# A change to a kernel

A Trainium2 kernel in Tile. Each change is traced through the code before it is run; then its result is given, and at the end why.

## The kernel

This version passes the check below.

~~~python
from contextlib import ExitStack
import concourse.bass as bass
import concourse.tile as tile
from concourse import mybir
from concourse.masks import make_identity
from concourse._compat import with_exitstack
F32 = mybir.dt.float32
F16 = mybir.dt.float16
I32 = mybir.dt.int32
AF = mybir.ActivationFunctionType
ALU = mybir.AluOpType
AX = mybir.AxisListType
ET = mybir.EngineType
PSUM = bass.MemoryType.PSUM
DRAM = bass.MemoryType.DRAM
CAP = 6
SX = 2.0 ** 11
SNUM = 2.0 ** -25
ONE = 2.0 ** 10
EPS_LN = 1e-5
EPS_DEN = 1e-6
FLT_EXP = 0x7F800000
PRODUCTS = ((0, 0), (0, 1), (1, 0))
@with_exitstack
def kernel_body(
    ctx: ExitStack,
    tc: tile.TileContext,
    x: bass.AP,
    w_attn: bass.AP,
    w_proj: bass.AP,
    gate_w: bass.AP,
    gate_b: bass.AP,
    expert_bias: bass.AP,
    w1: bass.AP,
    b1: bass.AP,
    w2: bass.AP,
    b2: bass.AP,
    out: bass.AP,
):
    nc = tc.nc
    B, T, D = x.shape
    E, _, FF = w1.shape
    P = 128
    N = B * T
    NT = N // P
    TB = T // P
    KD = D // P
    KF = FF // P
    NP = D // 32
    BLK = 2 * P
    NJ = E * CAP
    xf = x.rearrange("b t d -> (b t) d")
    of = out.rearrange("b t d -> (b t) d")
    cp = ctx.enter_context(tc.tile_pool(name="const", bufs=1))
    dp = ctx.enter_context(tc.tile_pool(name="dram", bufs=1, space=DRAM))
    pstack = ctx.enter_context(ExitStack())
    ps = pstack.enter_context(tc.tile_pool(name="ps", bufs=1, space=PSUM))
    def psum(tag, name, dt=F32):
        return ps.tile([P, 512 if dt == F32 else 1024], dt, tag=tag, name=name, bufs={"B": 2}.get(tag, 1))
    idf = cp.tile([P, P], F32, name="idf")
    make_identity(nc, idf)
    idh = cp.tile([P, P], F16, name="idh")
    nc.vector.tensor_copy(idh, idf)
    ones = cp.tile([P, P], F32, name="ones")
    nc.vector.memset(ones, 1.0)
    onesh = cp.tile([P, P], F16, name="onesh")
    nc.vector.memset(onesh, 1.0)
    trih = cp.tile([P, P], F16, name="trih")
    nc.gpsimd.affine_select(trih, onesh, [[1, P]], ALU.is_gt, 0.0, base=0, channel_multiplier=-1)
    cmask = cp.tile([P, NP, 64], F32, name="cmask")
    nc.vector.memset(cmask, SNUM)
    for h in range(2):
        nc.gpsimd.affine_select(
            cmask[64 * h : 64 * h + 64], cmask[64 * h : 64 * h + 64],
            [[0, NP], [1, 64]], ALU.is_ge, 0.0, base=0, channel_multiplier=-1,
        )
    smask = cp.tile([P, 2, NP, 17], F32, name="smask")
    nc.vector.memset(smask, SNUM)
    nc.gpsimd.affine_select(
        smask, smask, [[0, 2], [-16, NP], [0, 17]], ALU.is_ge, 0.0, base=0, channel_multiplier=1
    )
    nc.gpsimd.affine_select(
        smask, smask, [[0, 2], [16, NP], [0, 17]], ALU.is_ge, 0.0, base=15, channel_multiplier=-1
    )
    mhalf = cp.tile([P, 8], F32, name="mhalf")
    nc.vector.memset(mhalf, -0.5)
    def pow2_rsqrt(dst, src, n, pool, nm):
        r = pool.tile([P, n], F32, name=f"p2r_{nm}")
        nc.gpsimd.tensor_tensor(r, src, mhalf[:, 0:n], ALU.pow)
        nc.vector.tensor_scalar(dst.bitcast(I32), r.bitcast(I32), FLT_EXP, None, ALU.bitwise_and)
    wqk = [cp.tile([P, KD, 3, 2, P], F16, name=f"wqkv{h}") for h in range(2)]
    wpj = [cp.tile([P, 2, D], F16, name=f"wpj{h}") for h in range(2)]
    wga = [cp.tile([P, KD, E], F16, name=f"wga{h}") for h in range(2)]
    scl = cp.tile([P, 8], F32, name="scl")
    cqk = cp.tile([P, 2], F32, name="cqk")
    sqk = cp.tile([P, 2], F32, name="sqk")
    cpj = cp.tile([P, 1], F32, name="cpj")
    cga = cp.tile([P, 1], F32, name="cga")
    epsd = cp.tile([P, 1], F32, name="epsd")
    gbt = cp.tile([P, E], F32, name="gbt")
    with tc.tile_pool(name="winit", bufs=1) as wi:
        wr = wi.tile([P, 6, D], F32, name="wr")
        nc.scalar.dma_start(wr, w_attn.rearrange("(c p) i -> p c i", p=P))
        wpr = wi.tile([P, 2, D], F32, name="wpr")
        nc.scalar.dma_start(wpr, w_proj.rearrange("(c p) i -> p c i", p=P))
        wgr = wi.tile([E, D], F32, name="wgr")
        nc.scalar.dma_start(wgr, gate_w)
        gb1 = wi.tile([P, E], F32, name="gb1")
        nc.scalar.dma_start(gb1, gate_b.rearrange("(o e) -> o e", o=1).to_broadcast((P, E)))
        nc.scalar.dma_start(gbt, expert_bias.rearrange("(o e) -> o e", o=1).to_broadcast((P, E)))
        nc.vector.tensor_tensor(gbt, gbt, gb1, ALU.add)
        rn = wi.tile([P, 9], F32, name="rn")
        nc.vector.memset(rn, 0.0)
        junk = wi.tile([P, D], F32, name="junk")
        for c in range(6):
            nc.scalar.activation(junk, wr[:, c, :], AF.Square, accum_out=rn[:, c : c + 1])
        for c in range(2):
            nc.scalar.activation(junk, wpr[:, c, :], AF.Square, accum_out=rn[:, 6 + c : 7 + c])
        nc.scalar.activation(junk[:E], wgr, AF.Square, accum_out=rn[:E, 8:9])
        rm = wi.tile([P, 5], F32, name="rm")
        nc.vector.tensor_reduce(rm[:, 0:4], rn[:, 0:8].rearrange("p (a b) -> p a b", b=2), AX.X, ALU.max)
        nc.vector.tensor_copy(rm[:, 4:5], rn[:, 8:9])
        ra = wi.tile([P, 8], F32, name="ra")
        nc.gpsimd.partition_all_reduce(ra[:, 0:5], rm, P, bass.bass_isa.ReduceOp.max)
        nc.vector.tensor_scalar(ra[:, 0:5], ra[:, 0:5], 1e-30, None, ALU.add)
        nc.vector.tensor_scalar(ra[:, 5:7], ra[:, 0:2], 512.0, 2.0, ALU.mult, ALU.add)
        nc.vector.memset(ra[:, 7:8], 1.0)
        pw = wi.tile([P, 8], F32, name="pw")
        pow2_rsqrt(pw, ra, 8, wi, "att")
        nc.vector.tensor_scalar(scl[:, 0:5], pw[:, 0:5], 2.0 ** 15, None, ALU.mult)
        ci = wi.tile([P, 5], F32, name="ci")
        nc.vector.reciprocal(ci, scl[:, 0:5])
        nc.vector.tensor_scalar(cqk, ci[:, 0:2], 1.0 / SX, None, ALU.mult)
        nc.vector.tensor_scalar(cga, ci[:, 4:5], 1.0 / SX, None, ALU.mult)
        nc.vector.tensor_scalar(sqk, pw[:, 5:7], 2.0 ** 15, None, ALU.mult)
        nc.vector.scalar_tensor_tensor(cpj, ci[:, 2:3], 16.0, ci[:, 3:4], ALU.mult, ALU.mult)
        nc.vector.scalar_tensor_tensor(epsd, sqk[:, 0:1], EPS_DEN * SNUM * ONE, sqk[:, 1:2], ALU.mult, ALU.mult)
        def split(pt, shp, hi, lo, col):
            nc.scalar.activation(hi, shp(pt), AF.Copy, scale=scl[:, col : col + 1])
            t = wi.tile([P, D], F32, name="wsp", bufs=2)
            nc.vector.tensor_scalar(t, pt, scl[:, col : col + 1], None, ALU.mult)
            nc.vector.tensor_tensor(lo, shp(t), hi, ALU.subtract)
        for k in range(KD):
            for t3 in range(3):
                pt = psum("VKTY"[(3 * k + t3) % 4], "ptw")[:, :D]
                for c in range(2):
                    nc.tensor.transpose(pt[:, c * P : (c + 1) * P], wr[:, 2 * t3 + c, k * P : (k + 1) * P], idf)
                split(
                    pt,
                    lambda a: a.rearrange("i (p o d) -> i o p d", o=2, d=16),
                    wqk[0][:, k, t3].rearrange("i o (p d) -> i o p d", d=16),
                    wqk[1][:, k, t3].rearrange("i o (p d) -> i o p d", d=16),
                    t3,
                )
        wpp = wi.tile([P, 2, 2, P], F32, name="wpp")
        for o in range(2):
            nc.vector.tensor_copy(
                wpp[:, :, o, :].rearrange("r c (p d) -> r c p d", d=16),
                wpr.rearrange("r c (p o d) -> r c p o d", o=2, d=16)[:, :, :, o, :],
            )
        for o in range(2):
            pt = psum("VK"[o], "ptp")[:, :D]
            for c in range(2):
                nc.tensor.transpose(pt[:, c * P : (c + 1) * P], wpp[:, c, o, :], idf)
            split(pt, lambda a: a, wpj[0][:, o, :], wpj[1][:, o, :], 3)
        pt = psum("V", "ptg")[:, : KD * E]
        for k in range(KD):
            nc.tensor.transpose(pt[:, k * E : (k + 1) * E], wgr[:, k * P : (k + 1) * P], idf[:E, :E])
        split2 = wi.tile([P, KD * E], F32, name="wsg")
        nc.vector.tensor_scalar(split2, pt, scl[:, 4:5], None, ALU.mult)
        nc.vector.tensor_copy(wga[0].rearrange("p k e -> p (k e)"), split2)
        nc.vector.tensor_tensor(
            wga[1].rearrange("p k e -> p (k e)"), split2, wga[0].rearrange("p k e -> p (k e)"), ALU.subtract
        )
    xres = cp.tile([P, NT, D], F32, name="xres")
    NR = 16
    xT = cp.tile([P, 2 * KD, NR * P], F16, name="xT")
    def ring(t, n=1):
        return slice((t % NR) * P, (t % NR) * P + n * P)
    xn_d = dp.tile([N, 2 * D], F16, name="xn_d")
    lgs = cp.tile([P, NT, E], F32, name="lgs")
    ec = ctx.enter_context(tc.tile_pool(name="ec", bufs=1))
    wps = [ctx.enter_context(tc.tile_pool(name="ewa", bufs=1))]
    sp = ctx.enter_context(tc.tile_pool(name="est", bufs=3))
    lctx = ctx.enter_context(ExitStack())
    lp = lctx.enter_context(tc.tile_pool(name="ln", bufs=3))
    XL = 4
    def load_x(g):
        nc.sync.dma_start(
            xres[:, g * XL : (g + 1) * XL, :], xf[g * XL * P : (g + 1) * XL * P, :].rearrange("(t p) d -> p t d", p=P)
        )
    def ln_stats(t0, n):
        st = lp.tile([P, n, 6], F32, name="st")
        mv = lp.tile([P, n, 2], F32, name="mv")
        for j in range(n):
            nc.vector.bn_stats(st[:, j, :], xres[:, t0 + j, :])
            nc.vector.bn_aggr(mv[:, j, :], st[:, j, :])
        ve = lp.tile([P, n], F32, name="ve")
        nc.vector.tensor_scalar(ve, mv[:, :, 1], EPS_LN, None, ALU.add)
        r0 = lp.tile([P, n], F32, name="r0")
        nc.gpsimd.tensor_tensor(r0, ve, mhalf[:, :n], ALU.pow)
        q0 = lp.tile([P, n], F32, name="q0")
        nc.vector.tensor_tensor(q0, r0, r0, ALU.mult)
        nc.vector.tensor_tensor(q0, q0, ve, ALU.mult)
        nc.vector.tensor_scalar(q0, q0, -0.5 * SX, 1.5 * SX, ALU.mult, ALU.add)
        rs = lp.tile([P, n], F32, name="rs")
        nc.vector.tensor_tensor(rs, r0, q0, ALU.mult)
        return mv, rs
    def ln_tile(t, mu, rs):
        xs = lp.tile([P, D], F32, name="xs")
        nc.vector.tensor_scalar(xs, xres[:, t, :], mu, rs, ALU.subtract, ALU.mult)
        xh = lp.tile([P, 2, D], F16, name="xh")
        nc.gpsimd.tensor_scalar(xh[:, 0, :], xs, 1.0, 0.0, ALU.mult, ALU.add)
        nc.vector.tensor_tensor(xh[:, 1, :], xs, xh[:, 0, :], ALU.subtract)
        nc.sync.dma_start(xn_d[t * P : (t + 1) * P, :], xh.rearrange("p h d -> p (h d)"))
        pt = psum("K", f"ptx{t}", F16)[:, : 4 * P].rearrange("p (c t) -> p c t", c=4)
        for c in range(4):
            nc.tensor.transpose(pt[:, c, :], xh[:, c // 2, (c % 2) * P : (c % 2 + 1) * P], idh)
        nc.scalar.copy(xT[:, :, ring(t)], pt)
    def gate_tile(t):
        lg = psum("T", f"lg{t}")[:, :E]
        i = 0
        for hx, hw in PRODUCTS:
            for k in range(KD):
                nc.tensor.matmul(
                    lg, xT[:, 2 * hx + k, ring(t)], wga[hw][:, k, :], start=(i == 0), stop=(i == 5)
                )
                i += 1
        nc.vector.scalar_tensor_tensor(lgs[:, t, :], lg, cga, gbt, ALU.mult, ALU.add)
    def ln_gen():
        for g in range(NT // 4):
            mv, rs = ln_stats(4 * g, 4)
            for j in range(4):
                ln_tile(4 * g + j, mv[:, j, 0:1], rs[:, j : j + 1])
                if 4 * g + j >= 1:
                    gate_tile(4 * g + j - 1)
                yield
        gate_tile(NT - 1)
        yield
    gidx = cp.tile([P, NJ], I32, name="gidx")
    sidx = cp.tile([P, NJ], I32, name="sidx")
    cnt = cp.tile([P, E], I32, name="cnt")
    def route_gen(rp):
        iot = rp.tile([P, P], F32, name="iot")
        nc.gpsimd.iota(iot, [[1, P]], base=0, channel_multiplier=0, allow_small_or_imprecise_dtypes=True)
        pid1 = rp.tile([P, 1], F32, name="pid1")
        nc.gpsimd.iota(pid1, [[0, 1]], base=1, channel_multiplier=1, allow_small_or_imprecise_dtypes=True)
        tid = rp.tile([P, NT], F32, name="tid")
        nc.gpsimd.iota(tid, [[1, NT]], base=0, channel_multiplier=0, allow_small_or_imprecise_dtypes=True)
        rev = rp.tile([P, NT, E], F32, name="rev")
        nc.gpsimd.iota(rev, [[0, NT], [-1, E]], base=E, channel_multiplier=0, allow_small_or_imprecise_dtypes=True)
        yield
        mx = rp.tile([P, NT], F32, name="mx")
        nc.vector.tensor_reduce(mx, lgs, AX.X, ALU.max)
        eq = rp.tile([P, NT, E], F32, name="eq")
        nc.vector.tensor_tensor(eq, lgs, mx.unsqueeze(2).to_broadcast((P, NT, E)), ALU.is_equal)
        yield
        nc.vector.tensor_tensor(eq, eq, rev, ALU.mult)
        fm = rp.tile([P, NT], F32, name="fm")
        nc.vector.tensor_reduce(fm, eq, AX.X, ALU.max)
        oh = rp.tile([P, NT, E], F16, name="oh")
        nc.vector.tensor_tensor(oh, rev, fm.unsqueeze(2).to_broadcast((P, NT, E)), ALU.is_equal)
        yield
        ohf = oh.rearrange("p t e -> p (t e)")
        prk = psum("T", "prk")[:, : NT * E]
        nc.tensor.matmul(prk, trih, ohf, start=True, stop=True)
        rk = rp.tile([P, NT, E], F32, name="rk")
        nc.vector.tensor_copy(rk, prk.rearrange("p (t e) -> p t e", e=E))
        pct = psum("T", "pct")[:, : NT * E]
        nc.tensor.matmul(pct, onesh, ohf, start=True, stop=True)
        ca = rp.tile([P, NT, E], F32, name="ca")
        nc.vector.tensor_copy(ca, pct.rearrange("p (t e) -> p t e", e=E))
        yield
        src = ca
        step = 1
        while step < NT:
            dst = rp.tile([P, NT, E], F32, name="scan", bufs=2)
            nc.vector.tensor_copy(dst[:, :step, :], src[:, :step, :])
            nc.vector.tensor_tensor(dst[:, step:, :], src[:, step:, :], src[:, : NT - step, :], ALU.add)
            src = dst
            step *= 2
            yield
        nc.vector.tensor_copy(cnt, src[:, NT - 1, :])
        nc.vector.tensor_tensor(rk, rk, src, ALU.add)
        nc.vector.tensor_tensor(rk, rk, ca, ALU.subtract)
        yield
        nc.vector.tensor_tensor(rk, rk, oh, ALU.mult)
        rank = rp.tile([P, NT], F32, name="rank")
        nc.vector.tensor_reduce(rank, rk, AX.X, ALU.add)
        yield
        ri = rp.tile([P, NT], I32, name="ri")
        nc.vector.tensor_copy(ri, rank)
        rq = rp.tile([P, NT], I32, name="rq")
        nc.vector.tensor_scalar(rq, ri, 7, None, ALU.logical_shift_right)
        qf = rp.tile([P, NT], F32, name="qf")
        nc.vector.tensor_copy(qf, rq)
        rl = rp.tile([P, NT], F32, name="rl")
        nc.vector.scalar_tensor_tensor(rl, qf, -128.0, rank, ALU.mult, ALU.add)
        yield
        jt = rp.tile([P, NT], F32, name="jt")
        nc.vector.tensor_scalar(jt, fm, -float(CAP), float(E * CAP), ALU.mult, ALU.add)
        nc.vector.tensor_tensor(jt, jt, qf, ALU.add)
        big = rp.tile([P, NT], F32, name="big")
        nc.vector.tensor_scalar(big, qf, CAP - 0.5, 4096.0, ALU.is_gt, ALU.mult)
        nc.vector.tensor_tensor(jt, jt, big, ALU.add)
        yield
        pf = rp.tile([P, 2 * NJ], F32, name="pf")
        CH = 8
        for c in range(0, NT, CH):
            cc = slice(c, c + CH)
            bt = rp.tile([P, CH, 2, NJ], F16, name="bt", bufs=2)
            at = rp.tile([P, CH, P], F16, name="at", bufs=2)
            nc.vector.tensor_tensor(
                at, iot.unsqueeze(1).to_broadcast((P, CH, P)), rl[:, cc].unsqueeze(2).to_broadcast((P, CH, P)),
                ALU.is_equal,
            )
            yield
            nc.vector.tensor_tensor(
                bt[:, :, 1, :], iot[:, :NJ].unsqueeze(1).to_broadcast((P, CH, NJ)),
                jt[:, cc].unsqueeze(2).to_broadcast((P, CH, NJ)), ALU.is_equal,
            )
            nc.vector.tensor_scalar(bt[:, :, 0, :], bt[:, :, 1, :], pid1, None, ALU.mult)
            nc.vector.tensor_tensor(
                bt[:, :, 1, :], bt[:, :, 1, :], tid[:, cc].unsqueeze(2).to_broadcast((P, CH, NJ)), ALU.mult
            )
            yield
            pp = psum("T", "pp")[:, : 2 * NJ]
            for t in range(CH):
                nc.tensor.matmul(
                    pp, at[:, t, :], bt[:, t, :, :].rearrange("p a j -> p (a j)"), start=(t == 0), stop=(t == CH - 1)
                )
            if c == 0:
                nc.vector.tensor_copy(pf, pp)
            else:
                nc.vector.tensor_tensor(pf, pf, pp, ALU.add)
            yield
        tk = rp.tile([P, NJ], F32, name="tk")
        nc.vector.scalar_tensor_tensor(tk, pf[:, NJ:], 128.0, pf[:, :NJ], ALU.mult, ALU.add)
        g0 = rp.tile([P, NJ], F32, name="g0")
        nc.vector.tensor_scalar(g0, tk, -1.0, 0.0, ALU.add, ALU.max)
        nc.vector.tensor_copy(gidx, g0)
        nc.vector.tensor_scalar(g0, tk, 0.5, 2.0 * N, ALU.is_lt, ALU.mult)
        nc.vector.tensor_tensor(g0, g0, tk, ALU.add)
        nc.vector.tensor_scalar(g0, g0, -1.0, None, ALU.add)
        nc.vector.tensor_copy(sidx, g0)
        yield
    b1t = ec.tile([P, E, KF], F32, name="b1t")
    nsq = ec.tile([P, E, 8], F32, name="nsq")
    ecs = ec.tile([P, E, 8], F32, name="ecs")
    bst = ec.tile([P, E, KF], F32, name="bst")
    WC = KD * FF
    WQ = WC // 2
    experts = {}
    def bias_gen():
        b1r = ec.tile([KF * E, P], F32, name="b1r")
        nc.scalar.dma_start(b1r, b1.rearrange("e (c f) -> (e c) f", f=P))
        nc.gpsimd.memset(nsq, 0.0)
        yield
        pb = psum("T", "pb")[:, : E * KF]
        nc.tensor.transpose(pb, b1r, idf[: KF * E, : KF * E])
        nc.vector.tensor_copy(b1t.rearrange("p e c -> p (e c)"), pb)
        yield
    def expert_gen(e):
        wp = wps[e % len(wps)]
        wh = wp.tile([P, 2 * WC], F16, name="wh")
        wl = wp.tile([P, 2 * WC], F16, name="wl")
        junk = ec.tile([P, WQ], F16, name="junke")
        sc = ecs[:, e, 0:3]
        s12 = ec.tile([P, 2], F32, name=f"s12_{e}")
        nc.scalar.activation(junk[:, :KF], b1t[:, e, :], AF.Square, scale=0.125, accum_out=nsq[:, e, 4:5])
        for m in range(2):
            quarters = []
            for i in range(2 * m, 2 * m + 2):
                wq = sp.tile([P, WQ], F32, name="wq")
                if m == 0:
                    nc.sync.dma_start(wq, w1[e, i * P : (i + 1) * P, :])
                else:
                    h = (i - 2) * (KF // 2) * P
                    nc.sync.dma_start(
                        wq.rearrange("p (k d) -> p k d", d=D),
                        w2[e, h : h + (KF // 2) * P, :].rearrange("(k p) d -> p k d", p=P),
                    )
                quarters.append(wq)
            yield
            for i in range(2):
                nc.scalar.activation(junk, quarters[i], AF.Square, accum_out=nsq[:, e, 2 * m + i : 2 * m + i + 1])
                yield
            n2 = ec.tile([P, 1], F32, name=f"n2_{e}_{m}")
            nc.vector.tensor_tensor(n2, nsq[:, e, 2 * m : 2 * m + 1], nsq[:, e, 2 * m + 1 : 2 * m + 2], ALU.add)
            if m == 0:
                nc.vector.tensor_tensor(n2, n2, nsq[:, e, 4:5], ALU.add)
            pn = psum("T", f"pn{e}_{m}")[:, 0:1]
            nc.tensor.matmul(pn, ones, n2, start=True, stop=True)
            n3 = ec.tile([P, 1], F32, name=f"n3_{e}_{m}")
            nc.vector.tensor_scalar(n3, pn, 1e-30, None, ALU.add)
            yield
            pow2_rsqrt(s12[:, m : m + 1], n3, 1, ec, f"e{e}_{m}")
            nc.vector.tensor_scalar(sc[:, m : m + 1], s12[:, m : m + 1], 2.0 ** 14, None, ALU.mult)
            if m == 0:
                nc.vector.tensor_scalar(bst[:, e, :], b1t[:, e, :], s12[:, 0:1], 2.0 ** 10, ALU.mult, ALU.mult)
            else:
                nc.vector.scalar_tensor_tensor(sc[:, 2:3], s12[:, 0:1], 2.0 ** 24, s12[:, 1:2], ALU.mult, ALU.mult)
                nc.vector.reciprocal(sc[:, 2:3], sc[:, 2:3])
            yield
            for i in range(2):
                qs_ = slice((2 * m + i) * WQ, (2 * m + i + 1) * WQ)
                col = sc[:, m : m + 1]
                nc.scalar.activation(wh[:, qs_], quarters[i], AF.Copy, scale=col)
                nc.vector.scalar_tensor_tensor(wl[:, qs_], quarters[i], col, wh[:, qs_], ALU.mult, ALU.subtract)
                yield
        experts[e] = dict(
            w1=[w[:, :WC].rearrange("p (k f) -> p k f", k=KD) for w in (wh, wl)],
            w2=[w[:, WC:].rearrange("p (k d) -> p k d", k=KF) for w in (wh, wl)],
            bs=bst[:, e, :], c2=ecs[:, e, 2:3],
        )
    actx = ctx.enter_context(ExitStack())
    fp = actx.enter_context(tc.tile_pool(name="attf", bufs=2))
    hp = actx.enter_context(tc.tile_pool(name="atth", bufs=2))
    yp = actx.enter_context(tc.tile_pool(name="atty", bufs=2))
    one = actx.enter_context(tc.tile_pool(name="atto", bufs=1))
    NST = 2
    qst = [one.tile([112, NP, BLK], F16, name=f"qst{i}") for i in range(NST)]
    kst = [one.tile([112, 2, NP, BLK], F16, name=f"kst{i}") for i in range(NST)]
    NV = 4
    vts = [[one.tile([P, 2, 2 * NP, 17], F16, name=f"v{i}_{h}") for h in range(2)] for i in range(NV)]
    for i in range(NST):
        nc.gpsimd.memset(qst[i], 0.0)
        nc.gpsimd.memset(kst[i], 0.0)
    for i in range(NV):
        for h in range(2):
            nc.gpsimd.memset(vts[i][h], 0.0)
        nc.gpsimd.memset(vts[i][0][0:64, 0, :, 16:17], ONE)
        nc.gpsimd.memset(vts[i][0][64:128, 1, :, 16:17], ONE)
    SW = 2 * NP * 17
    SH = NP * 17
    hls, kts, ahs, snap, pys, yhs, yTs, pSs = {}, {}, {}, {}, {}, {}, {}, {}
    def qk_part(g, t3):
        if t3 == 0:
            hls[g] = hp.tile([P, 2, 2, 2, BLK], F16, name="hl", bufs=4)
        hl = hls[g]
        tok = ring(2 * g, 2)
        pq = psum("A", f"pq{g}_{t3}").rearrange("p (o t) -> p o t", o=2)
        for o in range(2):
            i = 0
            for hw, hx in PRODUCTS:
                for k in range(KD):
                    nc.tensor.matmul(
                        pq[:, o, :], wqk[hw][:, k, t3, o, :], xT[:, 2 * hx + k, tok], start=(i == 0), stop=(i == 5)
                    )
                    i += 1
        ex = fp.tile([P, 2, BLK], F32, name="ex")
        nc.scalar.activation(ex, pq, AF.Exp, scale=cqk[:, t3 : t3 + 1])
        nc.gpsimd.tensor_scalar(ex, ex, 1.0, -1.0, ALU.min, ALU.add)
        nc.vector.scalar_tensor_tensor(ex, pq, cqk[:, t3 : t3 + 1], ex, ALU.mult, ALU.max)
        ff = fp.tile([P, 2, BLK], F32, name="ff")
        nc.scalar.activation(ff, ex, AF.Identity, scale=sqk[:, t3 : t3 + 1], bias=sqk[:, t3 : t3 + 1])
        nc.gpsimd.tensor_scalar(hl[:, 0, :, t3, :], ff, 1.0, 0.0, ALU.mult, ALU.add)
        nc.vector.tensor_tensor(hl[:, 1, :, t3, :], ff, hl[:, 0, :, t3, :], ALU.subtract)
    def stack_part(g):
        hl = hls[g]
        dd = dp.tile([2, 2, 2, P, BLK], F16, name="qk_d", bufs=3)
        nc.sync.dma_start(dd.rearrange("h o s r t -> r (h o s) t"), hl.rearrange("r h o s t -> r (h o s) t"))
        qs, ks = qst[g % NST], kst[g % NST]
        for o in range(2):
            for j in range(3):
                rw = slice(64 * o + 16 * j, 64 * o + 16 * j + 16)
                nc.sync.dma_start(qs[rw], dd[(0, 0, 1)[j], o, 0].rearrange("(p d) t -> d p t", d=16))
                nc.sync.dma_start(ks[rw, o], dd[(0, 1, 0)[j], o, 1].rearrange("(p d) t -> d p t", d=16))
    def v_part(t):
        vt = vts[t % NV]
        pv = psum("V", f"pv{t}")[:, : 2 * P].rearrange("p (c f) -> p c f", c=2)
        for c in range(2):
            r0 = ring(t).start + 64 * c
            cs = slice(r0, r0 + 64)
            for o in range(2):
                i = 0
                for hx, hw in PRODUCTS:
                    for k in range(KD):
                        nc.tensor.matmul(
                            pv[64 * o : 64 * o + 64, c, :], xT[:, 2 * hx + k, cs], wqk[hw][:, k, 2, o, :],
                            start=(i == 0), stop=(i == 5),
                        )
                        i += 1
        for o in range(2):
            rw = slice(64 * o, 64 * o + 64)
            pvo = pv[rw].rearrange("p c (q e) -> p (c q) e", e=16)
            nc.scalar.mul(vt[0][rw, o, :, 0:16], pvo, 2.0 ** -15)
            nc.vector.scalar_tensor_tensor(
                vt[1][rw, o, :, 0:16], pvo, 2.0 ** -15, vt[0][rw, o, :, 0:16], ALU.mult, ALU.subtract
            )
    def ktr_part(t):
        hl, tl = hls[t // 2], t % 2
        pk = psum("K", f"pk{t}", F16)[:, : 4 * P].rearrange("p (h c f) -> p h c f", h=2, c=2)
        for h in range(2):
            for c in range(2):
                for o in range(2):
                    nc.tensor.transpose(
                        pk[64 * o : 64 * o + 64, h, c, :],
                        hl[:, h, o, 1, tl * P + 64 * c : tl * P + 64 * c + 64], idh,
                    )
        kts[t] = yp.tile([P, 2, 2, P], F16, name="kt", bufs=3)
        nc.scalar.copy(kts[t], pk)
    def score_part(t, c):
        g, tl = t // 2, t % 2
        qs, ks = qst[g % NST], kst[g % NST]
        lt = slice(tl * P + 64 * c, tl * P + 64 * c + 64)
        pc = psum("B", f"pc{t}_{c}").rearrange("p (q t) -> p q t", q=NP)
        for q in range(NP):
            for o in range(2):
                nc.tensor.matmul(pc[64 * o : 64 * o + 64, q, :], ks[:, o, q, lt], qs[:, q, lt], start=True, stop=True)
        sc = fp.tile([P, NP, 64], F32, name="sc", bufs=3)
        nc.vector.tensor_tensor(sc, pc, cmask, ALU.mult)
        ah = hp.tile([P, NP, 64], F16, name="ah", bufs=4)
        al = hp.tile([P, NP, 64], F16, name="al", bufs=4)
        nc.scalar.copy(ah, sc)
        nc.gpsimd.tensor_tensor(al, sc, ah, ALU.subtract)
        ahs[t, c] = (ah, al)
    def state_part(t, c):
        ch = 2 * (t % TB) + c
        if ch == 2 * TB - 1:
            return
        if ch == 0:
            pSs[0] = psum("S", f"pS{t}")[:, :SW]
        pS, kt, vt = pSs[0], kts[t], vts[t % NV]
        for i, (hk, hv) in enumerate(PRODUCTS):
            nc.tensor.matmul(
                pS.rearrange("p (o f) -> p o f", o=2), kt[:, hk, c, :],
                vt[hv][:, :, c * NP : (c + 1) * NP, :].rearrange("p o q e -> p o (q e)"),
                start=(ch == 0 and i == 0), stop=(i == 2), skip_group_check=(ch > 0),
            )
        sf = yp.tile([P, SW], F32, name="sf")
        nc.vector.tensor_tensor(sf, pS, smask.rearrange("p o q e -> p (o q e)"), ALU.mult)
        sh = [yp.tile([P, SW], F16, name=f"sh{h}", bufs=4) for h in range(2)]
        nc.scalar.copy(sh[0], sf)
        nc.gpsimd.tensor_tensor(sh[1], sf, sh[0], ALU.subtract)
        snap[t, c] = sh
    def y_part(t, c):
        ch = 2 * (t % TB) + c
        g, tl = t // 2, t % 2
        if c == 0:
            pys[t] = psum("Y", f"py{t}")[:, :SW].rearrange("p (o q e) -> p o q e", o=2, e=17)
        py, hl, vt = pys[t], hls[g], vts[t % NV]
        lt = slice(tl * P + 64 * c, tl * P + 64 * c + 64)
        rw = slice(64 * c, 64 * c + 64)
        first = True
        if ch > 0:
            sh = snap.pop((t, 0) if c == 1 else (t - 1, 1))
            for o in range(2):
                for hq, hs in PRODUCTS:
                    nc.tensor.matmul(
                        py[rw, o].rearrange("p q e -> p (q e)"), hl[:, hq, o, 0, lt],
                        sh[hs][:, o * SH : (o + 1) * SH], start=first, stop=False,
                    )
                    first = False
        aa = ahs.pop((t, c))
        for q in range(NP):
            for i, (ha, hv) in enumerate(PRODUCTS):
                nc.tensor.matmul(
                    py[rw, :, q, :], aa[ha][:, q, :], vt[hv][:, :, c * NP + q, :],
                    start=first, stop=(q == NP - 1 and i == 2),
                )
                first = False
        if c == 0:
            return
        pyf = pys.pop(t).rearrange("p o q e -> p (o q) e")
        dn = yp.tile([P, 2 * NP], F32, name="dn")
        nc.vector.tensor_scalar(dn, pyf[:, :, 16], epsd, 1.0 / ONE, ALU.add, ALU.mult)
        nc.vector.reciprocal(dn, dn)
        yf = yp.tile([P, 2 * NP, 16], F32, name="yf")
        nc.vector.tensor_tensor(yf, pyf[:, :, 0:16], dn.unsqueeze(2).to_broadcast((P, 2 * NP, 16)), ALU.mult)
        yh = yp.tile([P, 2, D], F16, name="yh")
        yff = yf.rearrange("p q e -> p (q e)")
        nc.gpsimd.tensor_scalar(yh[:, 0, :], yff, 1.0, 0.0, ALU.mult, ALU.add)
        nc.vector.tensor_tensor(yh[:, 1, :], yff, yh[:, 0, :], ALU.subtract)
        yhs[t] = yh
    def ytr_part(t):
        yh = yhs.pop(t)
        pt = psum("T", f"pyt{t}", F16)[:, : 4 * P].rearrange("p (c t) -> p c t", c=4)
        for c in range(4):
            nc.tensor.transpose(pt[:, c, :], yh[:, c // 2, (c % 2) * P : (c % 2 + 1) * P], idh)
        yTs[t] = yp.tile([P, 4, P], F16, name="yT")
        nc.scalar.copy(yTs[t], pt)
    def proj_part(t):
        yT = yTs.pop(t)
        po = psum("T", f"po{t}")[:, :D]
        i = 0
        for hy, hw in PRODUCTS:
            for o in range(2):
                nc.tensor.matmul(po, yT[:, 2 * hy + o, :], wpj[hw][:, o, :], start=(i == 0), stop=(i == 5))
                i += 1
        nc.vector.scalar_tensor_tensor(xres[:, t, :], po, cpj, xres[:, t, :], ALU.mult, ALU.add)
    def take(gen, n):
        for _ in range(n):
            if next(gen, "done") == "done":
                return False
        return True
    for g in range(NT // XL):
        load_x(g)
    ln = ln_gen()
    take(ln, 4)
    ln_done = 4
    rctx = ExitStack()
    def later():
        rp = rctx.enter_context(tc.tile_pool(name="rt", bufs=1))
        yield from bias_gen()
        yield from route_gen(rp)
        yield from expert_gen(0)
    bg = later()
    def on(t, f, *a):
        if 0 <= t < NT:
            f(t, *a)
    for n in range(-4, NT + 2):
        on(n + 1, score_part, 0)
        on(n + 1, state_part, 0)
        on(n, y_part, 0)
        if n % 2 == 0 and 0 <= n // 2 + 2 < NT // 2:
            qk_part(n // 2 + 2, 0)
        elif n % 2 == 1 and 0 <= (n + 3) // 2 < NT // 2:
            qk_part((n + 3) // 2, 1)
            stack_part((n + 3) // 2)
        on(n + 1, score_part, 1)
        on(n + 1, state_part, 1)
        on(n, y_part, 1)
        on(n - 1, ytr_part)
        on(n + 2, v_part)
        on(n + 2, ktr_part)
        on(n - 1, proj_part)
        while ln_done < min(NT + 1, n + 14):
            take(ln, 1)
            ln_done += 1
            if ln_done > 2 * (n + 4) + 7:
                break
        if ln_done > NT:
            take(bg, 3)
    for _ in bg:
        pass
    rctx.close()
    actx.close()
    lctx.close()
    pstack.close()
    ps = ctx.enter_context(tc.tile_pool(name="ps2", bufs=1, space=PSUM))
    def psum(tag, name, dt=F32):
        return ps.tile(
            [P, 512 if dt == F32 else 1024], dt, tag=tag, name=name, bufs={"H": 4, "Y": 2}.get(tag, 1)
        )
    yt_d = dp.tile([N, D], F32, name="yt_d")
    ec2 = ctx.enter_context(tc.tile_pool(name="ec2", bufs=1))
    wps.append(ctx.enter_context(tc.tile_pool(name="ewb", bufs=1)))
    tp = ctx.enter_context(tc.tile_pool(name="et", bufs=3))
    b2t = ec2.tile([P, E, D], F32, name="b2t")
    nc.scalar.dma_start(
        b2t.rearrange("p e d -> p (e d)"), b2.rearrange("(o e) d -> o (e d)", o=1).to_broadcast((P, E * D))
    )
    engines = (ET.PE, ET.Activation, ET.DVE)
    NYO = 4
    yos = [ec2.tile([P, D], F32, name=f"yo{i}") for i in range(NYO)]
    for y in yos:
        nc.gpsimd.memset(y, 0.0)
    scatters = []
    def gather_tile(j):
        xg = tp.tile([P, 2 * D], F16, name="xg", bufs=6)
        nc.gpsimd.indirect_dma_start(
            out=xg, out_offset=None, in_=xn_d[:, :],
            in_offset=bass.IndirectOffsetOnAxis(ap=gidx[:, j : j + 1], axis=0),
        )
        return xg
    def transpose_tile(j, xg):
        pt = psum("T", f"pxt{j}", F16)[:, : 4 * P].rearrange("p (c t) -> p c t", c=4)
        for c in range(4):
            nc.tensor.transpose(pt[:, c, :], xg[:, c * P : (c + 1) * P], idh)
        xgt = tp.tile([P, 4, P], F16, name="xgt")
        nc.scalar.copy(xgt, pt)
        return xgt
    def ffn_tile(w, xgt, yo, j):
        hf = tp.tile([P, KF, P], F32, name="hf", bufs=2)
        hs = [tp.tile([P, KF, P], F16, name=f"hs{h}", bufs=2) for h in range(2)]
        for c in range(KF):
            ph = psum("H", f"ph{j}_{c}")[:, :P]
            i = 0
            for hw, hx in PRODUCTS:
                for k in range(KD):
                    nc.tensor.matmul(
                        ph, w["w1"][hw][:, k, c * P : (c + 1) * P], xgt[:, 2 * hx + k, :], start=(i == 0), stop=(i == 5)
                    )
                    i += 1
            nc.scalar.activation(hf[:, c, :], ph, AF.Relu, bias=w["bs"][:, c : c + 1], scale=2.0 ** -15)
            if c % 2 == 1:
                cs = slice(c - 1, c + 1)
                nc.vector.tensor_copy(hs[0][:, cs, :], hf[:, cs, :])
                nc.vector.tensor_tensor(hs[1][:, cs, :], hf[:, cs, :], hs[0][:, cs, :], ALU.subtract)
        py = psum("Y", f"pye{j}")[:, :D]
        i = 0
        for c in range(KF):
            for hh, hw in PRODUCTS:
                nc.tensor.matmul(py, hs[hh][:, c, :], w["w2"][hw][:, c, :], start=(i == 0), stop=(i == 3 * KF - 1))
                i += 1
        nc.vector.scalar_tensor_tensor(yo, py, w["c2"], w["b2"], ALU.mult, ALU.add)
    def scatter_tile(j, yo):
        ins = nc.gpsimd.indirect_dma_start(
            out=yt_d[:, :], out_offset=bass.IndirectOffsetOnAxis(ap=sidx[:, j : j + 1], axis=0), in_=yo,
            in_offset=None, bounds_check=N - 1, oob_is_err=False,
        )
        for s in scatters:
            tc.declare_no_dep(ins.ins, s.ins, reason="the tiles scatter to distinct rows")
        scatters.append(ins)
    GA = 4
    xgs = {j: gather_tile(j) for j in range(GA)}
    xgts = {0: transpose_tile(0, xgs.pop(0))}
    for e in range(E):
        w = dict(experts.pop(e), b2=b2t[:, e, :])
        ne = nc.values_load(cnt[0:1, e : e + 1], engines=engines, min_val=0, max_val=N)
        nxt = expert_gen(e + 1) if e + 1 < E else iter(())
        for i in range(CAP):
            j = e * CAP + i
            if j + GA < NJ:
                xgs[j + GA] = gather_tile(j + GA)
            if j + 1 < NJ:
                xgts[j + 1] = transpose_tile(j + 1, xgs.pop(j + 1))
            yo = yos[j % NYO]
            xgt = xgts.pop(j)
            if i < 2:
                ffn_tile(w, xgt, yo, j)
            else:
                with tc.If(ne > i * P):
                    ffn_tile(w, xgt, yo, j)
            scatter_tile(j, yo)
            take(nxt, 4)
        for _ in nxt:
            pass
    with tc.tile_pool(name="fin", bufs=4) as op:
        for c in range(NT // 2):
            ya = op.tile([P, 2, D], F32, name="ya")
            rows = slice(c * 2 * P, (c + 1) * 2 * P)
            nc.sync.dma_start(ya, yt_d[rows, :].rearrange("(t p) d -> p t d", p=P))
            nc.vector.tensor_tensor(ya, ya, xres[:, 2 * c : 2 * c + 2, :], ALU.add)
            nc.scalar.dma_start(of[rows, :].rearrange("(t p) d -> p t d", p=P), ya)
_INS = [
    "L0_attn_x", "L0_attn_w_attn", "L0_attn_w_proj", "L0_ffn_gate_w", "L0_ffn_gate_b",
    "L0_ffn_expert_bias", "L0_ffn_w1", "L0_ffn_b1", "L0_ffn_w2", "L0_ffn_b2",
]
_OUTS = [((4, 1024, 256), "float32")]
def kernel(**inputs):
    import numpy as _np
    import concourse.bacc as _bacc
    import concourse.tile as _tile
    from concourse import mybir as _mybir
    from concourse.bass_utils import run_bass_kernel_spmd as _run
    nc = _bacc.Bacc("TRN2", target_bir_lowering=False, num_devices=1)
    arrays, args = {}, []
    for name in _INS:
        a = _np.ascontiguousarray(inputs[name])
        arrays[f"in_{name}_dram"] = a
        args.append(nc.dram_tensor(f"in_{name}_dram", a.shape, _mybir.dt.from_np(a.dtype), kind="ExternalInput").ap())
    for i, (shape, dtype) in enumerate(_OUTS):
        dt = _mybir.dt.from_np(_np.dtype(dtype))
        args.append(nc.dram_tensor(f"out_{i}_dram", shape, dt, kind="ExternalOutput").ap())
    with _tile.TileContext(nc) as tc:
        kernel_body(tc, *args)
    r = _run(nc, [arrays], core_ids=[0])
    got = tuple(r.results[0][f"out_{i}_dram"] for i in range(len(_OUTS)))
    return got[0]
~~~

## The check

Each version is built for the chip and then run in the instruction-level simulator with its race detector on. The run must end, and the outputs must be finite and agree with the reference within bounds. A version can fail by a data race, a semaphore race, a deadlock, NaN or inf, wrong values, a read of memory that it has not written, or a refusal by the build. The simulator fills memory that was never written with NaN and refuses most reads of bytes that still belong to an earlier tile. Tile gives a tile its slot at its first write; tiles of one tag take their slots in the order in which the code first writes them, while other ready work may be reordered; a deadlock over slots is found when the kernel is built. The race detector takes semaphore waits and drains, with what follows from them, as order. Queue order serves between TensorE's matmuls and transposes, except in the row-tile case below; on another engine it does not order a compute instruction's write after an earlier compute instruction's read, whatever the distance. It also counts as data races, when nothing orders them, two engines on one PSUM bank and 32-partition quadrant, reads included; two matmuls from different row tiles of one tiling mode into one bank and quadrant; and two Pool instructions in which different Q7 cores both read or both write the same 16 partitions, the cores being counted from each operand's start partition. A wait on an engine's compute instruction covers its earlier compute instructions. Most reads of SBUF or PSUM bytes last written under another tensor's name are refused, padding included.

## Change 1, to the kernel above

~~~diff
--- before.py
+++ after.py
@@ -189,30 +189,42 @@
         nc.sync.dma_start(
             xres[:, g * XL : (g + 1) * XL, :], xf[g * XL * P : (g + 1) * XL * P, :].rearrange("(t p) d -> p t d", p=P)
         )
-    def ln_stats(t0, n):
-        st = lp.tile([P, n, 6], F32, name="st")
-        mv = lp.tile([P, n, 2], F32, name="mv")
-        for j in range(n):
-            nc.vector.bn_stats(st[:, j, :], xres[:, t0 + j, :])
-            nc.vector.bn_aggr(mv[:, j, :], st[:, j, :])
-        ve = lp.tile([P, n], F32, name="ve")
-        nc.vector.tensor_scalar(ve, mv[:, :, 1], EPS_LN, None, ALU.add)
-        r0 = lp.tile([P, n], F32, name="r0")
-        nc.gpsimd.tensor_tensor(r0, ve, mhalf[:, :n], ALU.pow)
-        q0 = lp.tile([P, n], F32, name="q0")
-        nc.vector.tensor_tensor(q0, r0, r0, ALU.mult)
-        nc.vector.tensor_tensor(q0, q0, ve, ALU.mult)
+    lns = {}
+    def ln_stats(t):
+        g, j = t // 4, t % 4
+        if j == 0:
+            lns[g] = dict(
+                st=lp.tile([P, 4, 6], F32, name="st"), mv=lp.tile([P, 4, 2], F32, name="mv", bufs=4),
+                rs=lp.tile([P, 4], F32, name="rs", bufs=4),
+            )
+        d = lns[g]
+        nc.vector.bn_stats(d["st"][:, j, :], xres[:, t, :])
+        nc.vector.bn_aggr(d["mv"][:, j, :], d["st"][:, j, :])
+        if j == 3:
+            d["ve"] = lp.tile([P, 4], F32, name="ve")
+            nc.vector.tensor_scalar(d["ve"], d["mv"][:, :, 1], EPS_LN, None, ALU.add)
+            d["r0"] = lp.tile([P, 4], F32, name="r0")
+            nc.gpsimd.tensor_tensor(d["r0"], d["ve"], mhalf[:, :4], ALU.pow)
+    def ln_rstd(g):
+        d = lns[g]
+        q0 = lp.tile([P, 4], F32, name="q0")
+        nc.vector.tensor_tensor(q0, d["r0"], d["r0"], ALU.mult)
+        nc.vector.tensor_tensor(q0, q0, d["ve"], ALU.mult)
         nc.vector.tensor_scalar(q0, q0, -0.5 * SX, 1.5 * SX, ALU.mult, ALU.add)
-        rs = lp.tile([P, n], F32, name="rs")
-        nc.vector.tensor_tensor(rs, r0, q0, ALU.mult)
-        return mv, rs
-    def ln_tile(t, mu, rs):
+        nc.vector.tensor_tensor(d["rs"], d["r0"], q0, ALU.mult)
+    def ln_norm(t):
+        d, j = lns[t // 4], t % 4
         xs = lp.tile([P, D], F32, name="xs")
-        nc.vector.tensor_scalar(xs, xres[:, t, :], mu, rs, ALU.subtract, ALU.mult)
+        nc.vector.tensor_scalar(xs, xres[:, t, :], d["mv"][:, j, 0:1], d["rs"][:, j : j + 1], ALU.subtract, ALU.mult)
         xh = lp.tile([P, 2, D], F16, name="xh")
         nc.gpsimd.tensor_scalar(xh[:, 0, :], xs, 1.0, 0.0, ALU.mult, ALU.add)
+        lns["xs", t], lns["xh", t] = xs, xh
+    def ln_lo(t):
+        xs, xh = lns.pop(("xs", t)), lns["xh", t]
         nc.vector.tensor_tensor(xh[:, 1, :], xs, xh[:, 0, :], ALU.subtract)
         nc.sync.dma_start(xn_d[t * P : (t + 1) * P, :], xh.rearrange("p h d -> p (h d)"))
+    def ln_tr(t):
+        xh = lns.pop(("xh", t))
         pt = psum("K", f"ptx{t}", F16)[:, : 4 * P].rearrange("p (c t) -> p c t", c=4)
         for c in range(4):
             nc.tensor.transpose(pt[:, c, :], xh[:, c // 2, (c % 2) * P : (c % 2 + 1) * P], idh)
@@ -227,16 +239,6 @@
                 )
                 i += 1
         nc.vector.scalar_tensor_tensor(lgs[:, t, :], lg, cga, gbt, ALU.mult, ALU.add)
-    def ln_gen():
-        for g in range(NT // 4):
-            mv, rs = ln_stats(4 * g, 4)
-            for j in range(4):
-                ln_tile(4 * g + j, mv[:, j, 0:1], rs[:, j : j + 1])
-                if 4 * g + j >= 1:
-                    gate_tile(4 * g + j - 1)
-                yield
-        gate_tile(NT - 1)
-        yield
     gidx = cp.tile([P, NJ], I32, name="gidx")
     sidx = cp.tile([P, NJ], I32, name="sidx")
     cnt = cp.tile([P, E], I32, name="cnt")
@@ -419,13 +421,12 @@
     yp = actx.enter_context(tc.tile_pool(name="atty", bufs=2))
     one = actx.enter_context(tc.tile_pool(name="atto", bufs=1))
     NST = 2
-    qst = [one.tile([112, NP, BLK], F16, name=f"qst{i}") for i in range(NST)]
+    qst = [one.tile([112, NP, BLK], F16, name=f"qst{i}") for i in range(NST + 1)]
     kst = [one.tile([112, 2, NP, BLK], F16, name=f"kst{i}") for i in range(NST)]
     NV = 4
     vts = [[one.tile([P, 2, 2 * NP, 17], F16, name=f"v{i}_{h}") for h in range(2)] for i in range(NV)]
-    for i in range(NST):
-        nc.gpsimd.memset(qst[i], 0.0)
-        nc.gpsimd.memset(kst[i], 0.0)
+    for q in qst + kst:
+        nc.gpsimd.memset(q, 0.0)
     for i in range(NV):
         for h in range(2):
             nc.gpsimd.memset(vts[i][h], 0.0)
@@ -433,11 +434,10 @@
         nc.gpsimd.memset(vts[i][0][64:128, 1, :, 16:17], ONE)
     SW = 2 * NP * 17
     SH = NP * 17
-    hls, kts, ahs, snap, pys, yhs, yTs, pSs = {}, {}, {}, {}, {}, {}, {}, {}
-    def qk_part(g, t3):
+    exs, hls, kts, ahs, snap, pys, yhs, yTs, pSs, scs, sfs, pvs, yfs = {}, {}, {}, {}, {}, {}, {}, {}, {}, {}, {}, {}, {}
+    def qk_pe(g, t3):
         if t3 == 0:
             hls[g] = hp.tile([P, 2, 2, 2, BLK], F16, name="hl", bufs=4)
-        hl = hls[g]
         tok = ring(2 * g, 2)
         pq = psum("A", f"pq{g}_{t3}").rearrange("p (o t) -> p o t", o=2)
         for o in range(2):
@@ -448,25 +448,33 @@
                         pq[:, o, :], wqk[hw][:, k, t3, o, :], xT[:, 2 * hx + k, tok], start=(i == 0), stop=(i == 5)
                     )
                     i += 1
+        col = slice(t3, t3 + 1)
         ex = fp.tile([P, 2, BLK], F32, name="ex")
-        nc.scalar.activation(ex, pq, AF.Exp, scale=cqk[:, t3 : t3 + 1])
-        nc.gpsimd.tensor_scalar(ex, ex, 1.0, -1.0, ALU.min, ALU.add)
-        nc.vector.scalar_tensor_tensor(ex, pq, cqk[:, t3 : t3 + 1], ex, ALU.mult, ALU.max)
-        ff = fp.tile([P, 2, BLK], F32, name="ff")
-        nc.scalar.activation(ff, ex, AF.Identity, scale=sqk[:, t3 : t3 + 1], bias=sqk[:, t3 : t3 + 1])
-        nc.gpsimd.tensor_scalar(hl[:, 0, :, t3, :], ff, 1.0, 0.0, ALU.mult, ALU.add)
-        nc.vector.tensor_tensor(hl[:, 1, :, t3, :], ff, hl[:, 0, :, t3, :], ALU.subtract)
-    def stack_part(g):
+        nc.scalar.activation(ex, pq, AF.Exp, scale=cqk[:, col])
+        x1 = fp.tile([P, 2, BLK], F32, name="x1")
+        nc.scalar.activation(x1, pq, AF.Identity, scale=cqk[:, col], bias=1.0)
+        exs[g, t3] = (ex, x1)
+    def qk_phi(g, t3):
+        ex, x1 = exs[g, t3]
+        nc.vector.scalar_tensor_tensor(ex, ex, 1.0, x1, ALU.min, ALU.max)
+        nc.scalar.activation(hls[g][:, 0, :, t3, :], ex, AF.Copy, scale=sqk[:, t3 : t3 + 1])
+    def qk_lo(g, t3):
+        ex, _ = exs.pop((g, t3))
         hl = hls[g]
-        dd = dp.tile([2, 2, 2, P, BLK], F16, name="qk_d", bufs=3)
-        nc.sync.dma_start(dd.rearrange("h o s r t -> r (h o s) t"), hl.rearrange("r h o s t -> r (h o s) t"))
-        qs, ks = qst[g % NST], kst[g % NST]
+        nc.vector.scalar_tensor_tensor(
+            hl[:, 1, :, t3, :], ex, sqk[:, t3 : t3 + 1], hl[:, 0, :, t3, :], ALU.mult, ALU.subtract
+        )
+        dd = dp.tile([2, 2, P, BLK], F16, name=f"qk_d{t3}", bufs=3)
+        nc.sync.dma_start(dd.rearrange("h o r t -> r h o t"), hl[:, :, :, t3, :])
+        dst = qst[g % (NST + 1)] if t3 == 0 else kst[g % NST]
         for o in range(2):
             for j in range(3):
                 rw = slice(64 * o + 16 * j, 64 * o + 16 * j + 16)
-                nc.sync.dma_start(qs[rw], dd[(0, 0, 1)[j], o, 0].rearrange("(p d) t -> d p t", d=16))
-                nc.sync.dma_start(ks[rw, o], dd[(0, 1, 0)[j], o, 1].rearrange("(p d) t -> d p t", d=16))
-    def v_part(t):
+                h = ((0, 0, 1), (0, 1, 0))[t3][j]
+                nc.sync.dma_start(
+                    dst[rw] if t3 == 0 else dst[rw, o], dd[h, o].rearrange("(p d) t -> d p t", d=16)
+                )
+    def v_pe(t):
         vt = vts[t % NV]
         pv = psum("V", f"pv{t}")[:, : 2 * P].rearrange("p (c f) -> p c f", c=2)
         for c in range(2):
@@ -481,10 +489,16 @@
                             start=(i == 0), stop=(i == 5),
                         )
                         i += 1
+        pvs[t] = []
         for o in range(2):
             rw = slice(64 * o, 64 * o + 64)
             pvo = pv[rw].rearrange("p c (q e) -> p (c q) e", e=16)
             nc.scalar.mul(vt[0][rw, o, :, 0:16], pvo, 2.0 ** -15)
+            pvs[t].append(pvo)
+    def v_lo(t):
+        vt = vts[t % NV]
+        for o, pvo in enumerate(pvs.pop(t)):
+            rw = slice(64 * o, 64 * o + 64)
             nc.vector.scalar_tensor_tensor(
                 vt[1][rw, o, :, 0:16], pvo, 2.0 ** -15, vt[0][rw, o, :, 0:16], ALU.mult, ALU.subtract
             )
@@ -502,14 +516,17 @@
         nc.scalar.copy(kts[t], pk)
     def score_part(t, c):
         g, tl = t // 2, t % 2
-        qs, ks = qst[g % NST], kst[g % NST]
+        qs, ks = qst[g % (NST + 1)], kst[g % NST]
         lt = slice(tl * P + 64 * c, tl * P + 64 * c + 64)
         pc = psum("B", f"pc{t}_{c}").rearrange("p (q t) -> p q t", q=NP)
         for q in range(NP):
             for o in range(2):
                 nc.tensor.matmul(pc[64 * o : 64 * o + 64, q, :], ks[:, o, q, lt], qs[:, q, lt], start=True, stop=True)
-        sc = fp.tile([P, NP, 64], F32, name="sc", bufs=3)
+        sc = fp.tile([P, NP, 64], F32, name="sc", bufs=2)
         nc.vector.tensor_tensor(sc, pc, cmask, ALU.mult)
+        scs[t, c] = sc
+    def score_split(t, c):
+        sc = scs.pop((t, c))
         ah = hp.tile([P, NP, 64], F16, name="ah", bufs=4)
         al = hp.tile([P, NP, 64], F16, name="al", bufs=4)
         nc.scalar.copy(ah, sc)
@@ -530,6 +547,11 @@
             )
         sf = yp.tile([P, SW], F32, name="sf")
         nc.vector.tensor_tensor(sf, pS, smask.rearrange("p o q e -> p (o q e)"), ALU.mult)
+        sfs[t, c] = sf
+    def state_split(t, c):
+        if (t, c) not in sfs:
+            return
+        sf = sfs.pop((t, c))
         sh = [yp.tile([P, SW], F16, name=f"sh{h}", bufs=4) for h in range(2)]
         nc.scalar.copy(sh[0], sf)
         nc.gpsimd.tensor_tensor(sh[1], sf, sh[0], ALU.subtract)
@@ -571,10 +593,12 @@
         yh = yp.tile([P, 2, D], F16, name="yh")
         yff = yf.rearrange("p q e -> p (q e)")
         nc.gpsimd.tensor_scalar(yh[:, 0, :], yff, 1.0, 0.0, ALU.mult, ALU.add)
+        yhs[t] = (yh, yff)
+    def y_lo(t):
+        yh, yff = yhs[t]
         nc.vector.tensor_tensor(yh[:, 1, :], yff, yh[:, 0, :], ALU.subtract)
-        yhs[t] = yh
     def ytr_part(t):
-        yh = yhs.pop(t)
+        yh, _ = yhs.pop(t)
         pt = psum("T", f"pyt{t}", F16)[:, : 4 * P].rearrange("p (c t) -> p c t", c=4)
         for c in range(4):
             nc.tensor.transpose(pt[:, c, :], yh[:, c // 2, (c % 2) * P : (c % 2 + 1) * P], idh)
@@ -596,9 +620,6 @@
         return True
     for g in range(NT // XL):
         load_x(g)
-    ln = ln_gen()
-    take(ln, 4)
-    ln_done = 4
     rctx = ExitStack()
     def later():
         rp = rctx.enter_context(tc.tile_pool(name="rt", bufs=1))
@@ -609,31 +630,54 @@
     def on(t, f, *a):
         if 0 <= t < NT:
             f(t, *a)
-    for n in range(-4, NT + 2):
-        on(n + 1, score_part, 0)
-        on(n + 1, state_part, 0)
-        on(n, y_part, 0)
-        if n % 2 == 0 and 0 <= n // 2 + 2 < NT // 2:
-            qk_part(n // 2 + 2, 0)
-        elif n % 2 == 1 and 0 <= (n + 3) // 2 < NT // 2:
-            qk_part((n + 3) // 2, 1)
-            stack_part((n + 3) // 2)
-        on(n + 1, score_part, 1)
-        on(n + 1, state_part, 1)
-        on(n, y_part, 1)
-        on(n - 1, ytr_part)
-        on(n + 2, v_part)
-        on(n + 2, ktr_part)
-        on(n - 1, proj_part)
-        while ln_done < min(NT + 1, n + 14):
-            take(ln, 1)
-            ln_done += 1
-            if ln_done > 2 * (n + 4) + 7:
-                break
-        if ln_done > NT:
-            take(bg, 3)
-    for _ in bg:
-        pass
+    def ln_ahead(t):
+        on(t, ln_stats)
+        if t % 4 == 0 and 0 < t <= NT:
+            ln_rstd(t // 4 - 1)
+    with tc.manual_schedule():
+        L0, LS = 9, 15
+        for t in range(LS - 5):
+            ln_ahead(t)
+        for t in range(L0 - 5):
+            ln_norm(t)
+            ln_lo(t)
+            ln_tr(t)
+            if t < L0 - 6:
+                gate_tile(t)
+        for n in range(-5, NT + 2):
+            qg, qt = (n + 5) // 2, (n + 5) % 2
+            has_q = qg < NT // 2
+            on(n + 1, score_part, 0)
+            on(n + 1, state_part, 0)
+            on(n - 1, ytr_part)
+            on(n + 1, score_split, 0)
+            on(n + 1, state_split, 0)
+            on(n, y_part, 0)
+            on(n + L0, ln_norm)
+            ln_ahead(n + LS)
+            if has_q:
+                qk_pe(qg, qt)
+            on(n - 1, proj_part)
+            on(n + 1, score_part, 1)
+            on(n + 1, state_part, 1)
+            on(n + L0, ln_lo)
+            if has_q:
+                qk_phi(qg, qt)
+            on(n + 1, score_split, 1)
+            on(n + 1, state_split, 1)
+            on(n, y_part, 1)
+            if has_q:
+                qk_lo(qg, qt)
+            on(n + 2, v_pe)
+            on(n + 2, ktr_part)
+            on(n + 2, v_lo)
+            on(n, y_lo)
+            on(n + L0, ln_tr)
+            on(n + L0 - 1, gate_tile)
+            if n + L0 - 1 > NT:
+                take(bg, 5)
+        for _ in bg:
+            pass
     rctx.close()
     actx.close()
     lctx.close()
~~~

### Trace

1. The diff, hunk by hunk.
- `ln_stats`/`ln_tile` become `ln_stats(t)`, `ln_rstd(g)`, `ln_norm`, `ln_lo`, `ln_tr`. `mv` and `rs` get bufs=4; the ring `xT` and PSUM tag K are still used.
- `ln_gen` goes.
- `qst` gains a third buffer; one memset loop covers `qst + kst`.
- `qk_part`/`stack_part` become `qk_pe`, `qk_phi`, `qk_lo`. `ff` goes, `x1` comes, and `qk_d` becomes `qk_d0`/`qk_d1`.
- `v_part` becomes `v_pe`/`v_lo`; `score_split`, `state_split` and `y_lo` are cut out; `sc` goes from 3 to 2 bufs.
- The main loop is rewritten inside `tc.manual_schedule()`, n from -5 to NT+1.

2. Statistics. NT = 32. The first loop runs `ln_ahead(0..9)`, with `ln_rstd(0)` at t=4 and `ln_rstd(1)` at t=8. Is `rs` written before `ln_norm` reads it? Norms 0 to 3 need group 0, which is done. At n=-5 `ln_norm(4)` needs group 1, done. Group g is first normed at n=4g-9, and `ln_rstd(g)` comes with `ln_ahead(4g+4)` at n=4g-11. Last: `ln_ahead(32)` at n=17 runs `ln_rstd(7)`, and norm 28 is at n=19. `on` skips the stats of tile 32, while the rstd branch has `t <= NT`. Every group is covered.

3. Slots in `lp`, if queues follow the code. `mv` of group g is first written at n=4g-15; group g-4 was last read by norm 4g-13 at n=4g-22. `st` for group 3 is written at t=12, after group 0's last use at t=3. `xs` and `xh` live within one iteration, with 3 bufs. No first write waits on a later reader.

4. Ring. `ln_tr(n+9)` writes slot (n+9)%16, which held tile n-7. Its readers were `v_pe(n-7)` in iteration n-9, `qk_pe` before that, and gate n-7 earlier still. `qk_pe` at n=-5 reads tiles 0 and 1, and 0 to 3 are transposed beforehand. At n=-3 it reads 2 and 3; for n=11, g=8 reads 16 and 17, transposed at n=7 and 8. The gate takes tiles 0, 1, 2 in the second loop, 3 at n=-5, and 31 at n=23. `take(bg, 5)` starts at n=25, so routing sees all of `lgs`.

5. `hl` has 4 bufs. Group g is first written by `qk_phi(g,0)` at n=2g-5. Group g-4's last reader is `y_part(2g-7,1)` at n=2g-7. For g=4 that is n=3 against n=1. Its k half arrives at n=2g-4; `ktr_part(2g)` runs at n=2g-2. Closed.

6. `qst` and `kst`. Could a DMA overwrite q still being scored? Group g's q is written at n=2g-5. Group g-2 is scored until n=2g-4, so two buffers would make the write wait for a later read, but the index is `g % (NST + 1)`. Group g-3's last score, t=2g-5, was at n=2g-6. The k of group g goes out in `qk_lo` at n=2g-4, after `score_part(n + 1, 1)` with t=2g-3 in the same iteration. Score of tile 2g is at n=2g-1. Rows 48-63 are zeroed for all three by `for q in qst + kst`.

7. The q/k staging. Old `dd[(0,0,1)[j], o, 0]` and `dd[(0,1,0)[j], o, 1]` match `((0, 0, 1), (0, 1, 0))[t3][j]`. The source `hl[:, :, :, t3, :]` has strides 1024, 512, 1 over h, o, t; the destination view `r h o t` matches. Both halves of that t3 are written before the DMA.

8. The feature map. Old: max(z, min(exp z,1)-1), then times s plus s. New: max(min(exp z,1), 1+z), then times s. For z=2 both give 3s; for z=-1 exp(-1) exceeds 0, so both give exp(-1)s. Low half: `ex*s - hi`, the same value. Operands: `x1` reads PSUM on ScalarE, legal; bias 1.0 is a plain immediate, which the Trainium skill's ScalarE page allows. The stt reads `ex` and `x1` in SBUF, both from partition 0. Both reads of bank A are now on ScalarE alone.

9. PSUM tags: B 2, and A, V, K, T, Y, S one each, 8 banks. Does another tile of a tag start before the old one is read? `pv` is read by `v_lo` with only `ktr_part` (K) between. `pyt`, `po`, `lg` each end with their read. `py` is finished in `y_part(n,1)` before `y_part(n+1,0)`. `v_lo` follows both `nc.scalar.mul`, so the ScalarE/VectorE pair on bank V is the old pair, which Tile's dependency on the tile separates. The PSUM page of the Trainium skill counts read beside read as a collision; that tracking covers it by bank.

10. `sh` has 4 bufs. At iteration n before `y_part(n,0)`: (n-1,1), (n,0), (n,1), (n+1,0) are live, exactly 4. `y_part(n,0)` pops (n-1,1) before `state_split(n+1,1)` writes. At a batch end `(t, c) not in sfs` returns. `ah`/`al`: 3 live before `y_part(n,0)`, 4 at most. `sc` and `sf` die in their split, so 2 suffice. `kt`, `yT`, `yh`: `y_lo(n)` comes before `ytr_part(n)` at n+1, and `yh` for n+1 is written after that transpose.

11. `vts`: `v_pe(n+2)` reuses the slot of n-2, whose `y_part` is past. State of n+1 reads what `v_lo(n+1)` wrote one iteration earlier. `proj_part(t)` updates `xres` at n=t+1, after the norm at n=t-9.

12. Space, taking E=8 and FF=1024, in bytes: const 64032, ec 5376, ewa 16384, est 12288, ln 6976, attf 12288, atth 24576, atty 15872, atto 37376, rt 16416. Sum 211584. The usable space is about 212,800, leaving about 1,200. The growth is 4096 for `qst`, less 2048 for `sc`, plus 64. It fits narrowly; E and FF are not printed, and the Trainium skill gives the limit as approximate.

13. Weighing. With queues in code order, every wait found points at an earlier line, so no slot cycle appears; values match, and no new read precedes its write. The riskiest access is the `kst` DMA in `qk_lo`, closed by `on(n + 1, score_part, 1)` standing above it; for q the third buffer does it. The remaining doubts are the narrow space sum and the undescribed `manual_schedule`. The forecast is that it passes.

Verdict before the run: it passes the check (chance of passing: 83 in 100).

### Result

The version passed the check.

## Why change 1 passed

A near version read memory that it had not written, or went out of bounds:

~~~text
RuntimeError: Attempt to read data for sbuf tensor lgs_214 (id: 50) accessed memory that's partially uninitialized
~~~

From that version to this one:

~~~diff
--- before.py
+++ after.py
@@ -422,11 +422,10 @@
     one = actx.enter_context(tc.tile_pool(name="atto", bufs=1))
     NST = 2
-    qst = [one.tile([112, NP, BLK], F16, name=f"qst{i}") for i in range(NST)]
+    qst = [one.tile([112, NP, BLK], F16, name=f"qst{i}") for i in range(NST + 1)]
     kst = [one.tile([112, 2, NP, BLK], F16, name=f"kst{i}") for i in range(NST)]
     NV = 4
     vts = [[one.tile([P, 2, 2 * NP, 17], F16, name=f"v{i}_{h}") for h in range(2)] for i in range(NV)]
-    for i in range(NST):
-        nc.gpsimd.memset(qst[i], 0.0)
-        nc.gpsimd.memset(kst[i], 0.0)
+    for q in qst + kst:
+        nc.gpsimd.memset(q, 0.0)
     for i in range(NV):
         for h in range(2):
@@ -468,5 +467,5 @@
         dd = dp.tile([2, 2, P, BLK], F16, name=f"qk_d{t3}", bufs=3)
         nc.sync.dma_start(dd.rearrange("h o r t -> r h o t"), hl[:, :, :, t3, :])
-        dst = qst[g % NST] if t3 == 0 else kst[g % NST]
+        dst = qst[g % (NST + 1)] if t3 == 0 else kst[g % NST]
         for o in range(2):
             for j in range(3):
@@ -518,5 +517,5 @@
     def score_part(t, c):
         g, tl = t // 2, t % 2
-        qs, ks = qst[g % NST], kst[g % NST]
+        qs, ks = qst[g % (NST + 1)], kst[g % NST]
         lt = slice(tl * P + 64 * c, tl * P + 64 * c + 64)
         pc = psum("B", f"pc{t}_{c}").rearrange("p (q t) -> p q t", q=NP)
@@ -524,5 +523,5 @@
             for o in range(2):
                 nc.tensor.matmul(pc[64 * o : 64 * o + 64, q, :], ks[:, o, q, lt], qs[:, q, lt], start=True, stop=True)
-        sc = fp.tile([P, NP, 64], F32, name="sc", bufs=3)
+        sc = fp.tile([P, NP, 64], F32, name="sc", bufs=2)
         nc.vector.tensor_tensor(sc, pc, cmask, ALU.mult)
         scs[t, c] = sc
@@ -644,4 +643,6 @@
             ln_lo(t)
             ln_tr(t)
+            if t < L0 - 6:
+                gate_tile(t)
         for n in range(-5, NT + 2):
             qg, qt = (n + 5) // 2, (n + 5) % 2
~~~

The rewrite drops `ln_gen`, which gated every tile, and splits the gating in two. Inside the loop `on(n + L0 - 1, gate_tile)` starts at n=-5 with `L0` = 9, so its first tile is 3 and its last is 31, at n=23. Tiles 0, 1 and 2 are written only by the prologue lines `if t < L0 - 6:` and `gate_tile(t)`, for t = 0, 1, 2. Together they fill all 32 columns of `lgs` before `take(bg, 5)` first runs at n=25, where `route_gen` reduces the whole of `lgs`.

The near version has no gate call in the prologue. Its message names `lgs_214` as "partially uninitialized", which fits three unwritten tiles. The reader is likely the `tensor_reduce` into `mx`, the first line that reads `lgs`; the message does not name the instruction. The deciding rule is the check's refusal of reads of unwritten bytes, and the code's loop bounds show which bytes those are.

The other risk is staging. Group g's q arrives at n=2g-5 while group g-2 is scored until n=2g-4; `qst[g % (NST + 1)]` separates them. The near version has two `qst` buffers, but its message concerns `lgs`, so its run does not show what they alone would do.

On a chip. No chip run of this version is shown, and a pass in the simulator leaves that open.

The trace in hindsight. The forecast was right. Step 4 decided it: it counted gates 0, 1, 2 in the second loop, 3 at n=-5, 31 at n=23, and routing from n=25; all recount. Step 6's q and k iterations also recount, but one clause of it is false: two buffers would not "make the write wait for a later read". The `qst` tiles are made once and kept, and the write of group g stands in the code before the score of tile 2g-3, so by the code that score would read group g's q and give wrong values. The clause concerns a version that the change does not use, so the forecast does not rest on it. In step 10 "4 at most" for `ah`/`al` is a loose bound: the peak is 3. Step 12 rests on the guess E=8, FF=1024; its sum of 211584 recounts on that guess. The result settles that the build accepts the space and that `tc.manual_schedule()` gives no deadlock here. Step 13 called the `kst` DMA the riskiest access; the near run shows that the gate's start was an equally thin place.

To carry over. When a generator is split into a prologue and a software-pipelined loop, count for each stage which tile indices the two parts cover, and check that their union fills every buffer that a later step reads whole.
